# A change to a kernel

A Trainium2 kernel in raw Bass. Each change is traced through the code before it is run; then its result is given, and at the end why.

## The inputs

From the reference program:

~~~python
kernel_name = 'mk_adj_resnorm_d1_adj_r2_ba96ea'
_drawn_inputs = setup_inputs
def setup_inputs(seed: int=0):
    np.random.seed(seed)
    _w = jnp.asarray
    def _rec_inputs():
        import jax
        import jax.numpy as jnp
        _gk = jax.random.key(seed)
        x = 7.22e-05 + 1 * jax.random.normal(jax.random.fold_in(_gk, 1), (128, 64, 512), jnp.float32)
        _a = jax.random.bernoulli(jax.random.fold_in(_gk, 2), 0.0625, (64, 64))
        _a = jnp.logical_or(_a, jnp.eye(64, dtype=bool))
        _af = _a.astype(jnp.float32)
        adj = _af
        return (x, adj)
    x, adj = _rec_inputs()
    def _L0_gnn_setup():
        import jax, jax.numpy as jnp
        import numpy as np
        EPS = 1e-08
        def _row_stochastic_causal(A, causal_mask):
            A = A * causal_mask
            deg = jnp.maximum(A.sum(axis=-1, keepdims=True), EPS)
            return A / deg
        key = jax.random.key(seed)
        k = jax.random.split(key, 5)
        B, N, D = (4, 1024, 512)
        s = 1.0 / np.sqrt(D)
        h = jax.random.normal(k[0], (B, N, D), dtype=jnp.float32)
        W_lang = jax.random.normal(k[1], (D, D), dtype=jnp.float32) * s
        W_grav = jax.random.normal(k[2], (D, D), dtype=jnp.float32) * s
        W_V = jax.random.normal(k[3], (D, D), dtype=jnp.float32) * s
        W_O = jax.random.normal(k[4], (D, D), dtype=jnp.float32) * s
        causal_mask = jnp.tril(jnp.ones((N, N), dtype=jnp.float32))
        gate_logit = jnp.zeros((), jnp.float32)
        log_sigma = jnp.zeros((), jnp.float32)
        return {'h': h, 'causal_mask': causal_mask, 'W_lang': W_lang, 'W_grav': W_grav, 'W_V': W_V, 'W_O': W_O, 'gate_logit': gate_logit, 'log_sigma': log_sigma}
    _L0_gnn_all = _L0_gnn_setup()
    _L0_gnn_in = {k: v for k, v in _L0_gnn_all.items() if k in ('W_lang', 'W_grav', 'W_V', 'W_O', 'gate_logit', 'log_sigma')}
    del _L0_gnn_all
    return {'x': x, 'adj': adj, 'L0_gnn_W_lang': _L0_gnn_in['W_lang'], 'L0_gnn_W_grav': _L0_gnn_in['W_grav'], 'L0_gnn_W_V': _L0_gnn_in['W_V'], 'L0_gnn_W_O': _L0_gnn_in['W_O'], 'L0_gnn_gate_logit': _L0_gnn_in['gate_logit'], 'L0_gnn_log_sigma': _L0_gnn_in['log_sigma']}
def setup_inputs(seed=0):
    import zlib
    import numpy as np
    out = dict(_drawn_inputs(seed))
    spreads = {}
    factors = {}
    for name, (base, spread) in spreads.items():
        noise = np.random.default_rng([zlib.crc32(name.encode()), seed]).standard_normal(out[name].shape)
        drawn = base * np.exp(spread * noise) if base else spread * noise
        out[name] = jnp.asarray(drawn.astype(out[name].dtype))
    for name, factor in factors.items():
        out[name] = (out[name] * factor).astype(out[name].dtype)
    return out
~~~

## The kernel

This version passes the check below. Parts that the changes do not touch are left out, as marked.

~~~python
from contextlib import ExitStack
import concourse.bass as bass
from concourse import mybir
from concourse.alu_op_type import AluOpType as ALU
ACT = mybir.ActivationFunctionType
F32 = mybir.dt.float32
F32R = mybir.dt.float32r
AX_X = mybir.AxisListType.X
P = 128
EPS_DEG = 1e-8
EPS_LN = 1e-5
LANG, GRAV = 0, 1
def adj_resnorm(nc, x, adj, w_lang, w_grav, w_v, w_o, gate_logit, log_sigma, out):
    NGRAPH, N, D = x.shape
    DC = D // P
    TILES = 4
    ROWS = TILES * P
    GROUPS = NGRAPH * N // ROWS
    RING = 4
# ... lines 20 to 26 stand in the diff
    x_rows = x.rearrange("(g t a) n d -> g t (a n) d", t=TILES, a=2)
    out_rows = out.rearrange("(g t a) n d -> g t (a n) d", t=TILES, a=2)
    AHEAD = SETUP_JOBS
    def first_job(g):
        return AHEAD + OJOBS if isinstance(g, int) and g == 0 else g * JOBS + AHEAD
    def first_hi(g):
        return g * HI_JOBS + (SETUP_JOBS + TJOBS)
    with ExitStack() as ctx:
        def sb(name, shape, dt=F32):
            return ctx.enter_context(nc.sbuf_tensor(name, shape, dt))
        def sem(name):
            return ctx.enter_context(nc.semaphore(name))
        ring = [ctx.enter_context(nc.psum_tensor(f"ring{i}", [P, 512], F32)) for i in range(RING)]
        gram = ctx.enter_context(nc.psum_tensor("gram", [P, TILES, 2, P], F32))
        trans = ctx.enter_context(nc.psum_tensor("trans", [P, TILES, P], F32))
        spread_ps = ctx.enter_context(nc.psum_tensor("spread_ps", [P, TILES, 2, N], F32))
# ... lines 43 to 55 left out
        minus_half = sb("minus_half", [P, TILES])
        plus_half = sb("plus_half", [P, TILES])
        ln_eps = sb("ln_eps", [P, TILES])
        w_rows = [sb(f"w_rows{i}", [P, DC, D]) for i in range(4)]
        u_hi = sb("u_hi", [P, 2, DC, D], F32R)
        u_lo = sb("u_lo", [P, 2, DC, D], F32R)
        c_hi = sb("c_hi", [P, DC, D], F32R)
        c_lo = sb("c_lo", [P, DC, D], F32R)
        xs = [sb(f"x{i}", [P, TILES, D]) for i in range(2)]
        hT_hi = [sb(f"hT_hi{i}", [P, DC, ROWS], F32R) for i in range(2)]
        hT_lo = [sb(f"hT_lo{i}", [P, DC, ROWS], F32R) for i in range(2)]
        yT_hi = sb("yT_hi", [P, DC, 2, ROWS], F32R)
        yT_lo = sb("yT_lo", [P, DC, 2, ROWS], F32R)
        v_hi = sb("v_hi", [P, TILES, D], F32R)
        v_lo = sb("v_lo", [P, TILES, D], F32R)
        w_hi = [yT_hi[:, :, i, :] for i in range(2)] + [v_hi[:, :, :]]
        w_lo = [yT_lo[:, :, i, :] for i in range(2)] + [v_lo[:, :, :]]
        woT_hi, woT_lo = hT_hi[1], hT_lo[1]
        raw, sym, att, att_s = (w_rows[0][:, i, :].rearrange("p (t w m) -> p t w m", w=2, m=N) for i in range(DC))
        diag = w_rows[1][:, 0, :].rearrange("p (t w m) -> p t w m", w=2, m=N)
        lang0, dist, expd = (w_rows[1][:, 1, i * TILES * N:(i + 1) * TILES * N].rearrange("p (t m) -> p t m", m=N)
                             if i < 2 else
                             w_rows[1][:, 2, 0:TILES * N].rearrange("p (t m) -> p t m", m=N) for i in range(3))
# ... lines 79 to 87 left out
        deg = sb("deg", [P, TILES, 2])
        deg_r = sb("deg_r", [P, TILES, 2])
        factor = sb("factor", [P, TILES, 2])
# ... lines 91 to 101 stand in the diff
        w_hi_ready = sem("w_hi_ready")
        w_lo_ready = sem("w_lo_ready")
# ... lines 104 to 109 stand in the diff
        sigma_exp = sem("sigma_exp")
        ring_filled = sem("ring_filled")
        hi_written = sem("hi_written")
        ring_drained = sem("ring_drained")
        gram_filled = sem("gram_filled")
# ... lines 115 to 134 left out
        kT_hi_ready = sem("kT_hi_ready")
        kT_lo_ready = sem("kT_lo_ready")
        stats_ready = sem("stats_ready")
# ... lines 138 to 143 stand in the diff
        def own(a, graph, *index):
            return a[(slice(graph * N, (graph + 1) * N), *index, slice(graph * N, (graph + 1) * N))]
        def groups(eng, first, middle, last):
            first(0, 0)
            with eng.Fori(0, GROUPS // 2 - 1) as pair:
                middle(pair * 2 + 1, 1)
                middle(pair * 2 + 2, 0)
            last(GROUPS - 1, 1)
        block = ctx.enter_context(nc.Block())
        @block.sync
        def _(sp):
            for which, w in enumerate((w_lang, w_grav)):
                for e in range(DC):
                    sp.dma_start(w_rows[which][:, e, :], w[e * P:(e + 1) * P, :]).then_inc(w_loaded[which][e], 16)
            for t in range(TILES):
                sp.dma_start(xs[0][:, t, :], x_rows[0, t]).then_inc(x_loaded[0], 16)
            sp.dma_start(w_rows[3][:, :, :], w_o.rearrange("(c p) d -> p c d", p=P)).then_inc(wo_loaded, 16)
            sp.dma_start(w_rows[2][:, :, :], w_v.rearrange("(c p) d -> p c d", p=P)).then_inc(wv_loaded, 16)
            for t in range(TILES):
                sp.dma_start(xs[1][:, t, :], x_rows[1, t]).then_inc(x_loaded[1], 16)
            def load(g, par):
                for t in range(TILES):
# ... lines 166 to 181 stand in the diff
            pool.memset(ident[:, :], 0.0).then_inc(consts, 1)
            pool.memset(same_graph[:, :].bitcast(F32), 0.0).then_inc(consts, 1)
            pool.memset(kmat[:, :, :], 0.0).then_inc(consts, 1)
            pool.memset(minus_half[:, :], -0.5).then_inc(consts, 1)
            pool.memset(plus_half[:, :], 0.5).then_inc(consts, 1)
            pool.memset(ln_eps[:, :], EPS_LN).then_inc(consts, 1)
            pool.memset(least_sum[:, :, :], EPS_DEG).then_inc(consts, 1)
            pool.wait_ge(consts, 7)
            pool.affine_select(out=ident[:, :], in_=ident[:, :], compare_op=ALU.not_equal, fill=1.0,
                               base=0, pattern=[[-1, P]], channel_multiplier=1).then_inc(consts, 1)
# ... lines 192 to 199 left out
            pool.tensor_tensor(mask[:, :], adj_own[:, :], not_eye[:, :], ALU.mult).then_inc(consts, 1)
            pool.wait_ge(scalars, 8)
            def norms(g):
                pool.wait_ge(diag_ready, g * 2 + 2)
                pool.tensor_tensor(exp_bias[:, :], norm2[:, :, GRAV], exponent_scale[:, :],
                                   ALU.mult).then_inc(cols_ready, 1)
                pool.tensor_scalar(clamped[:, :], norm2[:, :, LANG], EPS_DEG * EPS_DEG, None,
                                   ALU.max).then_inc(clamp_ready, 1)
                pool.tensor_copy(cols[:, :, GRAV], norm2[:, :, GRAV]).then_inc(cols_ready, 1)
                pool.wait_ge(clamp_ready, g + 1)
                pool.tensor_tensor(cols[:, :, LANG], clamped[:, :], minus_half[:, :],
                                   ALU.pow).then_inc(cols_ready, 1)
                pool.tensor_tensor(norm[:, :], clamped[:, :], plus_half[:, :], ALU.pow).then_inc(norm_ready, 1)
# ... lines 213 to 249 stand in the diff
                            last = pe.matmul(u_banks[which][i][:, i * P:], w[a][:, e, i * P:(i + 1) * P], w[b][:, e, i * P:],
                                             start=(e == 0 and n == 0), stop=(e == DC - 1 and n == 2))
                        if e == DC - 1:
# ... lines 253 to 260 stand in the diff
                    last.then_inc(ring_filled, 1)
# ... lines 262 to 274 stand in the diff
                                            xs[par][:, t, c * P:(c + 1) * P], ident[:, :])
                    last.then_inc(ring_filled, 1)
            def z_job(job, k, par):
                which, j = divmod(k, DC)
                take(job + k)
                pairs = []
                for i in range(j + 1):
# ... lines 282 to 306 stand in the diff
                    last = pe.transpose(trans[:, t, :], raw[:, t, :, :].rearrange("p w m -> p (w m)"), ident[:, :])
                last.then_inc(rawT_filled, 1)
            def spread(g):
                pe.wait_ge(cols_d_ready, g * 2 + 2)
                for part in range(2):
                    last = pe.matmul(spread_ps[:, :, :, :].rearrange("p t w m -> p (t w m)"), same_graph[:, :],
                                     cols_d[:, part].rearrange("p t w m -> p (t w m)"),
                                     start=(part == 0), stop=(part == 1))
                last.then_inc(spread_filled, 1)
            def k_transposes(g):
                pe.wait_ge(k_ready, g * 2 + 2)
                for t in range(TILES):
                    last = pe.transpose(trans[:, t, :], kmat[:, t, :], ident[:, :])
                last.then_inc(kT_filled, 1)
            def out_jobs(job, off, g):
                pe.wait_ge(kT_lo_ready, g + 1)
                for t in range(TILES):
                    take(job + (off + t))
                    split3(ring[(off + t) % RING][:, :],
                           [(kT_hi[:, t, :], kT_lo[:, t, :], v_hi[:, t, :], v_lo[:, t, :])]).then_inc(ring_filled, 1)
            def turn(g, par, post=True, ahead=True):
                job = first_job(g)
                for k in range(ZJOBS):
                    z_job(job, k, par)
                grams(job, g, par, post)
                off = ZJOBS
# ... lines 333 to 357 stand in the diff
            def hi(job, dst, src, scale=1.0):
                act.wait_ge(ring_filled, job + 1)
                act.activation(dst, src, ACT.Copy, scale=scale).then_inc(hi_written, 1)
            def z_hi(job, k):
                which, j = divmod(k, DC)
                hi(job + k, yT_hi[:, j, which, :], ring[k % RING][:, :])
            def exps(g):
                act.wait_ge(dist_ready, g + 1)
                for t in range(TILES):
                    act.activation(expd[:, t, :], dist[:, t, :], ACT.Exp, bias=exp_bias[:, t:t + 1],
                                   scale=scal[:, 7:8]).then_inc(exp_ready, 1)
# ... lines 369 to 374 stand in the diff
            def turn(g, par, post=True, ahead=True):
                job = first_job(g)
                z_hi(job, 0)
# ... lines 378 to 386 stand in the diff
                for b in range(2):
                    act.wait_ge(gram_filled, g * 2 + (b + 1))
                    tiles = slice(2 * b, 2 * b + 2)
                    for a in range(2):
                        act.activation(raw[a * N:(a + 1) * N, tiles, :, :], own(gram, a, tiles, slice(0, 2)),
# ... lines 392 to 404 stand in the diff
                    act.activation(w_hi[which][:, e, :], w_rows[which][:, e, :], ACT.Copy).then_inc(w_hi_ready, 1)
# ... lines 406 to 432 stand in the diff
                dve.wait_ge(hi_written, count)
                dve.tensor_tensor(dst, src, hi_part.bitcast(F32), ALU.subtract).then_inc(ring_drained, 1)
            def z_lo(base, k):
                which, j = divmod(k, DC)
                lo(base + (k + 1), yT_lo[:, j, which, :], ring[k % RING][:, :], yT_hi[:, j, which, :])
            def symmetric(g):
                dve.wait_ge(diag_ready, g * 2 + 2)
                dve.wait_ge(rawT_filled, g + 1)
                for a in range(2):
                    rows = slice(a * N, (a + 1) * N)
                    for w in range(2):
                        dve.tensor_tensor(sym[rows, :, w, :], trans[w * N:(w + 1) * N, :, rows],
                                          raw[rows, :, w, :], ALU.add).then_inc(sym_ready, 1)
                dve.wait_ge(sym_ready, g * 4 + 4)
                dve.scalar_tensor_tensor(out=lang0[:, :, :], in0=sym[:, :, LANG, :], scalar=0.0,
                                         in1=over_tiles(mask), op0=ALU.max, op1=ALU.mult).then_inc(lang0_ready, 1)
            def diagonals(g):
                dve.wait_ge(raw_copied, g * 4 + 4)
                dve.scalar_tensor_tensor(out=diag[:, :, :, :].rearrange("p t w m -> p (t w) m"),
                                         in0=raw[:, :, :, :].rearrange("p t w m -> p (t w) m"), scalar=2.0,
                                         in1=ident_own[:, :].rearrange("p (t m) -> p t m", t=1)
                                         .to_broadcast([P, 2 * TILES, N]),
                                         op0=ALU.mult, op1=ALU.mult).then_inc(diag_ready, 1)
                dve.wait_ge(diag_ready, g * 2 + 1)
                dve.tensor_reduce(norm2[:, :, :], diag[:, :, :, :], AX_X, ALU.add).then_inc(diag_ready, 1)
            def columns(g):
                dve.wait_ge(cols_ready, g * 3 + 3)
                dve.tensor_copy(cols_r[:, 0], cols[:, :, :]).then_inc(cols_r_ready, 1)
                dve.wait_ge(cols_r_ready, g * 2 + 1)
                dve.tensor_tensor(cols_r[:, 1], cols[:, :, :], cols_r[:, 0].bitcast(F32),
                                  ALU.subtract).then_inc(cols_r_ready, 1)
                dve.wait_ge(cols_r_ready, g * 2 + 2)
                for part in range(2):
                    dve.tensor_tensor(cols_d[:, part].rearrange("p t w m -> p (t w) m"),
                                      ident_own[:, :].rearrange("p (t m) -> p t m", t=1)
                                      .to_broadcast([P, 2 * TILES, N]),
                                      cols_r[:, part].bitcast(F32).rearrange("p t (w m) -> p (t w) m", m=1)
                                      .to_broadcast([P, 2 * TILES, N]), ALU.mult).then_inc(cols_d_ready, 1)
            def distances(g):
                dve.wait_ge(spread_filled, g + 1)
                dve.scalar_tensor_tensor(out=dist[:, :, :], in0=sym[:, :, GRAV, :], scalar=-2.0,
                                         in1=spread_ps[:, :, GRAV, :], op0=ALU.mult,
                                         op1=ALU.add).then_inc(dist_ready, 1)
                dve.wait_ge(lang0_ready, g + 1)
                dve.tensor_tensor(att[:, :, LANG, :], lang0[:, :, :], spread_ps[:, :, LANG, :],
                                  ALU.mult).then_inc(lang_ready, 1)
            def gravity(g):
                dve.wait_ge(exp_ready, g * TILES + TILES)
                dve.scalar_tensor_tensor(out=att[:, :, GRAV, :], in0=expd[:, :, :], scalar=1.0,
                                         in1=over_tiles(mask), op0=ALU.min, op1=ALU.mult).then_inc(grav_ready, 1)
                dve.wait_ge(grav_ready, g + 1)
                dve.wait_ge(lang_ready, g + 1)
                dve.tensor_reduce(rowsum[:, :, :], att[:, :, :, :], AX_X, ALU.add).then_inc(sums_ready, 1)
                dve.wait_ge(norm_ready, g * 2 + 2)
                dve.wait_ge(sums_ready, g * 2 + 1)
                dve.tensor_tensor(deg[:, :, :], rowsum[:, :, :], least_sum[:, :, :], ALU.max).then_inc(sums_ready, 1)
                dve.wait_ge(sums_ready, g * 2 + 2)
                dve.reciprocal(deg_r[:, :, :], deg[:, :, :]).then_inc(factor_ready, 1)
                dve.wait_ge(factor_ready, g * 2 + 1)
                dve.tensor_tensor(factor[:, :, :], deg_r[:, :, :], w_pair[:, :, :],
                                  ALU.mult).then_inc(factor_ready, 1)
            def combine(g):
                dve.wait_ge(factor_ready, g * 2 + 2)
                dve.tensor_tensor(att_s[:, :, :, :].rearrange("p t w m -> p (t w) m"),
                                  att[:, :, :, :].rearrange("p t w m -> p (t w) m"),
                                  factor[:, :, :].rearrange("p t (w m) -> p (t w) m", m=1)
                                  .to_broadcast([P, 2 * TILES, N]), ALU.mult).then_inc(scaled_ready, 1)
                dve.wait_ge(scaled_ready, g + 1)
                for a in range(2):
                    rows = slice(a * N, (a + 1) * N)
                    dve.tensor_tensor(own(kmat, a, slice(0, TILES)), att_s[rows, :, LANG, :],
                                      att_s[rows, :, GRAV, :], ALU.add).then_inc(k_ready, 1)
            def kT_lo_part(g):
                dve.wait_ge(kT_hi_ready, g + 1)
                dve.tensor_tensor(kT_lo[:, :, :], trans[:, :, :], kT_hi[:, :, :].bitcast(F32),
# ... lines 508 to 527 stand in the diff
            def turn(g, par, post=True, ahead=True):
                job = first_job(g)
                base = first_hi(g)
                z_lo(base, 0)
                if post:
                    distances(g - 1)
                z_lo(base, 1)
                z_lo(base, 2)
                if post:
                    gravity(g - 1)
                z_lo(base, 3)
                if post:
                    combine(g - 1)
                for k in range(DC, ZJOBS):
                    z_lo(base, k)
# ... lines 543 to 584 stand in the diff
                    dve.tensor_tensor(w_lo[which][:, e, :], w_rows[which][:, e, :],
                                      w_hi[which][:, e, :].bitcast(F32), ALU.subtract).then_inc(w_lo_ready, 1)
            dve.wait_ge(consts, 8)
# ... lines 588 to 591 left out
            dve.tensor_scalar(scal[:, 4:5], scal[:, 2:3], 1.0, None, ALU.add).then_inc(scalars, 1)
            dve.tensor_tensor(scal[:, 6:7], scal[:, 3:4], scal[:, 3:4], ALU.mult).then_inc(scalars, 1)
# ... lines 594 to 597 left out
            dve.tensor_scalar(scal[:, 7:8], scal[:, 8:9], -0.5, None, ALU.mult).then_inc(scalars, 1)
            dve.tensor_copy(w_pair[:, :, 0], scal[:, 5:6].to_broadcast([P, TILES])).then_inc(scalars, 1)
            dve.wait_ge(scalars, 6)
            dve.tensor_scalar(w_pair[:, :, 1], w_pair[:, :, 0], -1.0, 1.0, ALU.mult, ALU.add).then_inc(scalars, 1)
# ... lines 602 to 611 stand in the diff
                    if i < DC - 1:
# ... lines 613 to 642 stand in the diff
    import numpy as _np
    import concourse.bacc as _bacc
# ... lines 645 to 659 left out
~~~

## The check

Each version is built for the chip and then run in the instruction-level simulator with its race detector on. The run must end, and the outputs must be finite and agree with the reference within bounds. A version can fail by a data race, a semaphore race, a deadlock, NaN or inf, wrong values, a read of memory that it has not written, or a refusal by the build. The simulator fills memory that was never written with NaN and refuses most reads of bytes that still belong to an earlier tile.

## Change 1, to the kernel above

~~~diff
--- before.py
+++ after.py
@@ -20,7 +20,7 @@
     ZJOBS, VJOBS, TJOBS, OJOBS = 2 * DC, TILES, DC, TILES
     JOBS = ZJOBS + VJOBS + TJOBS + OJOBS
     HI_JOBS = ZJOBS + VJOBS + TJOBS
-    U_JOB, WOT_JOB, XT0_JOB, C_JOB = 0, 2 * DC, 3 * DC, 3 * DC + TJOBS
+    U_JOB, WOT_JOB, XT0_JOB, C_JOB = (0, 2 * DC + TJOBS), DC, 2 * DC, 3 * DC + TJOBS
     SETUP_JOBS = 2 * DC + DC + DC
     assert ROWS == 512 and P == 2 * N and D == 512 and JOBS % RING == 0 and SETUP_JOBS % RING == 0
     assert GROUPS % 2 == 0 and GROUPS >= 4
@@ -91,11 +91,13 @@
         kmat = sb("kmat", [P, TILES, P])
         kT_hi = sb("kT_hi", [P, TILES, P], F32R)
         kT_lo = sb("kT_lo", [P, TILES, P], F32R)
-        res = sb("res", [P, TILES, D])
+        res = w_rows[2:4]
         stats = sb("stats", [P, TILES, 6])
         moments = sb("moments", [P, TILES, 2])
         var_eps = sb("var_eps", [P, TILES])
+        minus_mean = sb("minus_mean", [P, TILES])
         rstd = sb("rstd", [P, TILES])
+        shift = sb("shift", [P, TILES])
         w_loaded = [[sem(f"w_loaded{i}_{e}") for e in range(DC)] for i in range(2)]
         wv_loaded = sem("wv_loaded")
         wo_loaded = sem("wo_loaded")
@@ -104,6 +106,7 @@
         small_loaded = sem("small_loaded")
         x_loaded = [sem(f"x_loaded{i}") for i in range(2)]
         out_stored = sem("out_stored")
+        warm_up_ready = sem("warm_up_ready")
         consts = sem("consts")
         own_ready = sem("own_ready")
         scalars = sem("scalars")
@@ -138,6 +141,7 @@
         moments_ready = sem("moments_ready")
         var_ready = sem("var_ready")
         rstd_ready = sem("rstd_ready")
+        shift_ready = sem("shift_ready")
         out_ready = sem("out_ready")
         def over_tiles(a):
             return a[:, :].rearrange("p (t m) -> p t m", t=1).to_broadcast([P, TILES, N])
@@ -166,16 +170,16 @@
                     sp.wait_ge(ring_drained, first_job(g) + (ZJOBS + t + 1))
                     src = x_rows[bass.ds(g + 1, 1), t].rearrange("g p d -> (g p) d")
                     sp.dma_start(xs[1 - par][:, t, :], src).then_inc(x_loaded[1 - par], 16)
-            def store(g):
+            def store(g, par):
                 for t in range(TILES):
                     sp.wait_ge(out_ready, g * TILES + (t + 1))
                     dst = out_rows[bass.ds(g, 1), t].rearrange("g p d -> (g p) d")
-                    sp.dma_start(dst, res[:, t, :]).then_inc(out_stored, 16)
+                    sp.dma_start(dst, res[par][:, t, :]).then_inc(out_stored, 16)
             def turn(g, par):
                 load(g, par)
-                store(g - 1)
-            groups(sp, lambda g, par: None, turn, lambda g, par: store(g - 1))
-            store(GROUPS - 1)
+                store(g - 1, 1 - par)
+            groups(sp, lambda g, par: None, turn, lambda g, par: store(g - 1, 1 - par))
+            store(GROUPS - 1, 1)
             sp.wait_ge(out_stored, 16 * TILES * GROUPS)
         @block.gpsimd
         def _(pool):
@@ -213,37 +217,47 @@
                 pool.wait_ge(norm_ready, g * 2 + 1)
                 pool.tensor_tensor(least_sum[:, :, LANG], norm[:, :], least_sum[:, :, GRAV],
                                    ALU.mult).then_inc(norm_ready, 1)
-            def deviations(g):
-                pool.wait_ge(moments_ready, g * TILES + TILES)
-                pool.tensor_tensor(var_eps[:, :], moments[:, :, 1], ln_eps[:, :], ALU.add).then_inc(var_ready, 1)
-                pool.wait_ge(var_ready, g + 1)
-                pool.tensor_tensor(rstd[:, :], var_eps[:, :], minus_half[:, :], ALU.pow).then_inc(rstd_ready, 1)
+            def deviations(count, n, tiles):
+                pool.wait_ge(moments_ready, count)
+                pool.tensor_tensor(var_eps[:, tiles], moments[:, tiles, 1], ln_eps[:, tiles],
+                                   ALU.add).then_inc(var_ready, 1)
+                pool.tensor_scalar(minus_mean[:, tiles], moments[:, tiles, 0], -1.0, None,
+                                   ALU.mult).then_inc(var_ready, 1)
+                pool.wait_ge(var_ready, n * 2 + 2)
+                pool.tensor_tensor(rstd[:, tiles], var_eps[:, tiles], minus_half[:, tiles],
+                                   ALU.pow).then_inc(rstd_ready, 1)
+                pool.wait_ge(rstd_ready, n + 1)
+                pool.tensor_tensor(shift[:, tiles], minus_mean[:, tiles], rstd[:, tiles],
+                                   ALU.mult).then_inc(shift_ready, 1)
             def turn(g, par):
+                deviations(g * TILES, g - 1, slice(0, TILES))
                 norms(g)
-                deviations(g - 1)
-            groups(pool, lambda g, par: norms(g), turn, turn)
+            def last_turn(g, par):
+                norms(g)
+                deviations(g * TILES, g - 1, slice(0, TILES))
+            groups(pool, lambda g, par: norms(g), turn, last_turn)
+            pool.wait_ge(out_ready, (GROUPS - 1) * TILES)
             for t in range(TILES):
-                pool.wait_ge(moments_ready, (GROUPS - 1) * TILES + t + 1)
-                pool.tensor_tensor(var_eps[:, t:t + 1], moments[:, t, 1:2], ln_eps[:, t:t + 1],
-                                   ALU.add).then_inc(var_ready, 1)
-                pool.wait_ge(var_ready, GROUPS + t)
-                pool.tensor_tensor(rstd[:, t:t + 1], var_eps[:, t:t + 1], minus_half[:, t:t + 1],
-                                   ALU.pow).then_inc(rstd_ready, 1)
+                deviations((GROUPS - 1) * TILES + t + 1, GROUPS - 1 + t, slice(t, t + 1))
         @block.tensor
         def _(pe):
             def take(job):
                 if not (isinstance(job, int) and job < RING):
                     pe.wait_ge(ring_drained, job - (RING - 1))
-            def split3(psum, pairs):
+            def split3(psum, pairs, first=True, final=True):
                 n = 0
                 for a_hi, a_lo, b_hi, b_lo in pairs:
                     for a, b in ((a_hi, b_hi), (a_hi, b_lo), (a_lo, b_hi)):
                         n += 1
-                        last = pe.matmul(psum, a, b, start=(n == 1), stop=(n == 3 * len(pairs)))
+                        last = pe.matmul(psum, a, b, start=(first and n == 1), stop=(final and n == 3 * len(pairs)))
                 return last
-            def set_up_u(which):
+            def warm_up(n):
+                pe.wait_ge(warm_up_ready, 1)
+                for _ in range(n):
+                    pe.matmul(gram[:, 0, :, :], hT_hi[1][:, 0, 0:P], hT_hi[1][:, 0, 0:2 * P], start=True, stop=True)
+            def set_up_u(which, chunks):
                 w = (w_hi[which], w_lo[which])
-                for e in range(DC):
+                for e in chunks:
                     pe.wait_ge(w_lo_ready, which * DC + e + 1)
                     for i in range(DC):
                         for n, (a, b) in enumerate(((0, 0), (0, 1), (1, 0))):
@@ -253,8 +267,8 @@
                             last.then_inc(ring_filled, 1)
             def set_up_woT():
                 pe.wait_ge(wo_loaded, 16)
-                pe.wait_ge(ring_drained, DC)
                 for f in range(DC):
+                    take(WOT_JOB + f)
                     for e in range(DC):
                         last = pe.transpose(ring[f][:, e * P:(e + 1) * P],
                                             w_rows[3][:, e, f * P:(f + 1) * P], ident[:, :])
@@ -262,13 +276,13 @@
             def set_up_c():
                 pe.wait_ge(w_lo_ready, 3 * DC)
                 for i in range(DC):
-                    take(C_JOB + i)
+                    pe.wait_ge(ring_drained, XT0_JOB + i + 1)
                     rows = slice(i * P, (i + 1) * P)
                     split3(ring[i][:, :], [(w_hi[2][:, f, rows], w_lo[2][:, f, rows], woT_hi[:, f, :], woT_lo[:, f, :])
                                            for f in range(DC)]).then_inc(ring_filled, 1)
-            def x_transposes(job, off, g, par):
+            def x_transposes(job, off, g, par, chunks):
                 pe.wait_ge(x_loaded[par], g * (8 * TILES) + 8 * TILES * (2 - par))
-                for c in range(DC):
+                for c in chunks:
                     take(job + (off + c))
                     for t in range(TILES):
                         last = pe.transpose(ring[(off + c) % RING][:, t * P:(t + 1) * P],
@@ -282,25 +296,34 @@
                     pairs.append((u_hi[:, which, i, j * P:(j + 1) * P], u_lo[:, which, i, j * P:(j + 1) * P],
                                   hT_hi[par][:, i, :], hT_lo[par][:, i, :]))
                 split3(ring[k % RING][:, :], pairs).then_inc(ring_filled, 1)
+            def v_part(off, t, par, chunks):
+                tile = slice(t * P, (t + 1) * P)
+                return split3(ring[off % RING][:, :],
+                              [(hT_hi[par][:, c, tile], hT_lo[par][:, c, tile], c_hi[:, c, :], c_lo[:, c, :])
+                               for c in chunks], first=(chunks[0] == 0), final=(chunks[-1] == DC - 1))
             def v_job(job, off, t, par):
                 take(job + off)
+                v_part(off, t, par, range(DC)).then_inc(ring_filled, 1)
+            def gram_part(t, par, chunks):
                 tile = slice(t * P, (t + 1) * P)
-                split3(ring[off % RING][:, :],
-                       [(hT_hi[par][:, c, tile], hT_lo[par][:, c, tile], c_hi[:, c, :], c_lo[:, c, :])
-                        for c in range(DC)]).then_inc(ring_filled, 1)
+                for c in chunks:
+                    for n, (a, b) in enumerate(((hT_hi, yT_hi), (hT_hi, yT_lo), (hT_lo, yT_hi))):
+                        last = pe.matmul(gram[:, t, :, :], a[par][:, c, tile], b[:, c, :, tile],
+                                         start=(c == 0 and n == 0), stop=(c == DC - 1 and n == 2))
+                return last
             def grams(job, g, par, post):
-                for t in range(TILES):
-                    tile = slice(t * P, (t + 1) * P)
-                    for c in range(DC):
-                        if t == 0 and c == DC - 1 and post:
-                            k_transposes(g - 1)
-                        if t == 0:
-                            pe.wait_ge(ring_drained, job + (DC + 1 + c))
-                        for n, (a, b) in enumerate(((hT_hi, yT_hi), (hT_hi, yT_lo), (hT_lo, yT_hi))):
-                            last = pe.matmul(gram[:, t, :, :], a[par][:, c, tile], b[:, c, :, tile],
-                                             start=(c == 0 and n == 0), stop=(c == DC - 1 and n == 2))
-                    if t % 2:
-                        last.then_inc(gram_filled, 1)
+                early = range(DC - 1)
+                for c in early:
+                    pe.wait_ge(ring_drained, job + (DC + 1 + c))
+                    gram_part(0, par, (c,))
+                gram_part(2, par, early)
+                if post:
+                    k_transposes(g - 1)
+                pe.wait_ge(ring_drained, job + ZJOBS)
+                gram_part(0, par, (DC - 1,))
+                gram_part(1, par, range(DC)).then_inc(gram_filled, 1)
+                gram_part(2, par, (DC - 1,))
+                gram_part(3, par, range(DC)).then_inc(gram_filled, 1)
             def raw_transposes(g):
                 pe.wait_ge(raw_copied, g * 4 + 4)
                 for t in range(TILES):
@@ -333,25 +356,35 @@
                 if post:
                     out_jobs(job, off, g - 1)
                     off += OJOBS
-                v_job(job, off, 0, par)
-                raw_transposes(g)
-                v_job(job, off + 1, 1, par)
-                if not ahead:
+                if ahead:
+                    v_job(job, off, 0, par)
+                    raw_transposes(g)
+                    for t in range(1, TILES):
+                        v_job(job, off + t, t, par)
+                    x_transposes(job, off + VJOBS, g + 1, 1 - par, range(DC - 1))
                     spread(g)
-                v_job(job, off + 2, 2, par)
-                v_job(job, off + 3, 3, par)
-                if ahead:
-                    x_transposes(job, off + VJOBS, g + 1, 1 - par)
+                    x_transposes(job, off + VJOBS, g + 1, 1 - par, (DC - 1,))
+                else:
+                    raw_transposes(g)
+                    v_job(job, off, 0, par)
+                    v_job(job, off + 1, 1, par)
                     spread(g)
+                    v_job(job, off + 2, 2, par)
+                    take(job + (off + 3))
+                    v_part(off + 3, 3, par, range(DC // 2))
+                    k_transposes(g)
+                    v_part(off + 3, 3, par, range(DC // 2, DC)).then_inc(ring_filled, 1)
+            warm_up(16)
+            set_up_u(LANG, range(DC))
+            set_up_u(GRAV, range(DC // 2))
             pe.wait_ge(consts, 8)
-            set_up_u(LANG)
-            set_up_u(GRAV)
             set_up_woT()
-            x_transposes(XT0_JOB, 0, 0, 0)
+            set_up_u(GRAV, range(DC // 2, DC - 1))
+            x_transposes(XT0_JOB, 0, 0, 0, range(DC))
+            set_up_u(GRAV, (DC - 1,))
             set_up_c()
             pe.wait_ge(own_ready, 4)
             groups(pe, lambda g, par: turn(g, par, post=False), turn, lambda g, par: turn(g, par, ahead=False))
-            k_transposes(GROUPS - 1)
             out_jobs(GROUPS * JOBS + (AHEAD - TJOBS), 0, GROUPS - 1)
         @block.scalar
         def _(act):
@@ -369,6 +402,10 @@
             def kT_hi_part(g):
                 act.wait_ge(kT_filled, g + 1)
                 act.activation(kT_hi[:, :, :], trans[:, :, :], ACT.Copy).then_inc(kT_hi_ready, 1)
+            def normalise_tile(count, t, par):
+                act.wait_ge(shift_ready, count)
+                act.activation(res[par][:, t, :], res[par][:, t, :], ACT.Identity, bias=shift[:, t:t + 1],
+                               scale=rstd[:, t:t + 1]).then_inc(out_ready, 1)
             def v_his(job, off, tiles):
                 for t in tiles:
                     hi(job + (off + t), v_hi[:, t, :], ring[(off + t) % RING][:, :])
@@ -378,9 +415,7 @@
                 z_hi(job, 1)
                 if post:
                     exps(g - 1)
-                z_hi(job, 2)
-                z_hi(job, 3)
-                for k in range(DC, ZJOBS):
+                for k in range(2, ZJOBS):
                     z_hi(job, k)
                 if post:
                     kT_hi_part(g - 1)
@@ -392,13 +427,26 @@
                                        ACT.Copy).then_inc(raw_copied, 1)
                 off = ZJOBS + (OJOBS if post else 0)
                 if ahead:
-                    v_his(job, off, range(TILES))
+                    if post:
+                        v_his(job, off, (0, 1))
+                        for t in (0, 1):
+                            normalise_tile(g, t, 1 - par)
+                        v_his(job, off, (2,))
+                        for t in (2, 3):
+                            normalise_tile(g, t, 1 - par)
+                        v_his(job, off, (3,))
+                    else:
+                        v_his(job, off, range(TILES))
                     for c in range(DC):
                         hi(job + (off + VJOBS + c), hT_hi[1 - par][:, c, :], ring[(off + c) % RING][:, :])
                 else:
                     v_his(job, off, (0, 1))
                     exps(g)
-                    v_his(job, off, (2, 3))
+                    v_his(job, off, (2,))
+                    kT_hi_part(g)
+                    v_his(job, off, (3,))
+                    for t in range(TILES):
+                        normalise_tile(g, t, 1 - par)
             for which in range(2):
                 for e in range(DC):
                     act.wait_ge(w_loaded[which][e], 16)
@@ -406,27 +454,29 @@
             act.wait_ge(small_loaded, 64)
             act.activation(scal[:, 2:3], scal[:, 0:1], ACT.Exp, scale=-1.0).then_inc(sigma_exp, 1)
             act.activation(scal[:, 3:4], scal[:, 1:2], ACT.Exp).then_inc(sigma_exp, 1)
-            for which in range(2):
+            def u_his(which):
                 for i in range(DC):
                     bank = u_banks[which][i]
-                    act.wait_ge(ring_filled, U_JOB + which * DC + i + 1)
+                    act.wait_ge(ring_filled, U_JOB[which] + i + 1)
                     a = act.activation(u_hi[:, which, i, i * P:(i + 1) * P], bank[:, i * P:(i + 1) * P],
                                        ACT.Copy, scale=0.5)
                     if i < DC - 1:
                         a = act.activation(u_hi[:, which, i, (i + 1) * P:], bank[:, (i + 1) * P:], ACT.Copy)
                     a.then_inc(hi_written, 1)
-                if which == LANG:
-                    act.wait_ge(wv_loaded, 16)
-                    for e in range(DC):
-                        act.activation(w_hi[2][:, e, :], w_rows[2][:, e, :], ACT.Copy).then_inc(w_hi_ready, 1)
+            u_his(LANG)
             for f in range(DC):
                 hi(WOT_JOB + f, woT_hi[:, f, :], ring[f][:, :])
+            act.wait_ge(wv_loaded, 16)
+            for e in range(DC):
+                act.activation(w_hi[2][:, e, :], w_rows[2][:, e, :], ACT.Copy).then_inc(w_hi_ready, 1)
             for c in range(DC):
                 hi(XT0_JOB + c, hT_hi[0][:, c, :], ring[c][:, :])
+            u_his(GRAV)
             for i in range(DC):
                 hi(C_JOB + i, c_hi[:, i, :], ring[i][:, :])
             groups(act, lambda g, par: turn(g, par, post=False), turn, lambda g, par: turn(g, par, ahead=False))
-            kT_hi_part(GROUPS - 1)
+            for t in range(TILES):
+                normalise_tile(GROUPS + t, t, 1)
         @block.vector
         def _(dve):
             def lo(count, dst, src, hi_part):
@@ -508,20 +558,13 @@
                                   ALU.subtract).then_inc(kT_lo_ready, 1)
             def residual_tile(job, off, t, par):
                 dve.wait_ge(ring_filled, job + (off + t + 1))
-                dve.tensor_tensor(res[:, t, :], ring[(off + t) % RING][:, :], xs[par][:, t, :],
+                dve.tensor_tensor(res[par][:, t, :], ring[(off + t) % RING][:, :], xs[par][:, t, :],
                                   ALU.add).then_inc(ring_drained, 1)
-            def statistics_tile(job, off, t):
+            def statistics_tile(job, off, t, par):
                 dve.wait_ge(ring_drained, job + (off + t + 1))
-                dve.bn_stats(stats[:, t, :], res[:, t, :]).then_inc(stats_ready, 1)
+                dve.bn_stats(stats[:, t, :], res[par][:, t, :]).then_inc(stats_ready, 1)
             def aggregate_tile(t):
                 dve.bn_aggr(moments[:, t, :], stats[:, t, :]).then_inc(moments_ready, 1)
-            def normalise_tile(t):
-                dve.tensor_scalar(res[:, t, :], res[:, t, :], moments[:, t, 0:1], rstd[:, t:t + 1],
-                                  ALU.subtract, ALU.mult).then_inc(out_ready, 1)
-            def normalise(g):
-                dve.wait_ge(rstd_ready, g + 1)
-                for t in range(TILES):
-                    normalise_tile(t)
             def v_los(base, off, tiles):
                 for t in tiles:
                     lo(base + (ZJOBS + t + 1), v_lo[:, t, :], ring[(off + t) % RING][:, :], v_hi[:, t, :])
@@ -543,42 +586,49 @@
                 off = ZJOBS
                 if post:
                     kT_lo_part(g - 1)
-                    if not isinstance(g, int) or g > 1:
-                        dve.wait_ge(out_stored, g * (16 * TILES) - 16 * TILES)
-                    for t in range(TILES):
-                        residual_tile(job, off, t, 1 - par)
                     if ahead:
+                        if par == 0:
+                            dve.wait_ge(out_stored, (g - 1) * (16 * TILES))
                         for t in range(TILES):
-                            statistics_tile(job, off, t)
+                            residual_tile(job, off, t, 1 - par)
+                        for t in range(TILES):
+                            statistics_tile(job, off, t, 1 - par)
                         dve.wait_ge(stats_ready, g * TILES)
+                        for t in range(TILES):
+                            aggregate_tile(t)
                     off += OJOBS
-                diagonals(g)
-                if post and ahead:
-                    for t in range(TILES):
-                        aggregate_tile(t)
-                v_los(base, off, (0,))
-                symmetric(g)
-                v_los(base, off, (1,))
-                columns(g)
                 if ahead:
+                    diagonals(g)
+                    v_los(base, off, (0,))
+                    symmetric(g)
+                    v_los(base, off, (1,))
+                    columns(g)
                     v_los(base, off, (2, 3))
                     for c in range(DC):
                         lo(base + (ZJOBS + VJOBS + c + 1), hT_lo[1 - par][:, c, :], ring[(off + c) % RING][:, :],
                            hT_hi[1 - par][:, c, :])
-                    if post:
-                        normalise(g - 1)
                 else:
+                    diagonals(g)
                     for t in range(TILES):
-                        statistics_tile(job, off - OJOBS, t)
+                        residual_tile(job, off - OJOBS, t, 1 - par)
+                    columns(g)
+                    symmetric(g)
+                    v_los(base, off, (0,))
+                    distances(g)
+                    v_los(base, off, (1,))
+                    for t in (0, 1):
+                        statistics_tile(job, off - OJOBS, t, 1 - par)
+                    gravity(g)
+                    combine(g)
+                    v_los(base, off, (2,))
+                    for t in (2, 3):
+                        statistics_tile(job, off - OJOBS, t, 1 - par)
                     dve.wait_ge(stats_ready, g * TILES)
                     for t in range(TILES):
                         aggregate_tile(t)
-                    distances(g)
-                    v_los(base, off, (2,))
-                    gravity(g)
-                    combine(g)
+                    kT_lo_part(g)
                     v_los(base, off, (3,))
-                    normalise(g - 1)
+            dve.memset(hT_hi[1][:, 0, 0:2 * P].bitcast(F32), 0.0).then_inc(warm_up_ready, 1)
             for which in range(2):
                 for e in range(DC):
                     dve.wait_ge(w_hi_ready, which * DC + e + 1)
@@ -602,10 +652,10 @@
             dve.wait_ge(scalars, 7)
             dve.tensor_copy(exponent_scale[:, :], scal[:, 7:8].to_broadcast([P, TILES])).then_inc(scalars, 1)
             dve.wait_ge(consts, 10)
-            for which in range(2):
+            def u_los(which):
                 for i in range(DC):
                     bank = u_banks[which][i]
-                    dve.wait_ge(hi_written, U_JOB + which * DC + i + 1)
+                    dve.wait_ge(hi_written, U_JOB[which] + i + 1)
                     d = dve.scalar_tensor_tensor(
                         out=u_lo[:, which, i, i * P:(i + 1) * P], in0=bank[:, i * P:(i + 1) * P], scalar=0.5,
                         in1=u_hi[:, which, i, i * P:(i + 1) * P].bitcast(F32), op0=ALU.mult, op1=ALU.subtract)
@@ -613,30 +663,27 @@
                         d = dve.tensor_tensor(u_lo[:, which, i, (i + 1) * P:], bank[:, (i + 1) * P:],
                                               u_hi[:, which, i, (i + 1) * P:].bitcast(F32), ALU.subtract)
                     d.then_inc(ring_drained, 1)
-                if which == LANG:
-                    for e in range(DC):
-                        dve.wait_ge(w_hi_ready, 2 * DC + e + 1)
-                        dve.tensor_tensor(w_lo[2][:, e, :], w_rows[2][:, e, :], w_hi[2][:, e, :].bitcast(F32),
-                                          ALU.subtract).then_inc(w_lo_ready, 1)
+            u_los(LANG)
             for f in range(DC):
                 lo(WOT_JOB + f + 1, woT_lo[:, f, :], ring[f][:, :], woT_hi[:, f, :])
+            for e in range(DC):
+                dve.wait_ge(w_hi_ready, 2 * DC + e + 1)
+                dve.tensor_tensor(w_lo[2][:, e, :], w_rows[2][:, e, :], w_hi[2][:, e, :].bitcast(F32),
+                                  ALU.subtract).then_inc(w_lo_ready, 1)
             for c in range(DC):
                 lo(XT0_JOB + c + 1, hT_lo[0][:, c, :], ring[c][:, :], hT_hi[0][:, c, :])
+            u_los(GRAV)
             for i in range(DC):
                 lo(C_JOB + i + 1, c_lo[:, i, :], ring[i][:, :], c_hi[:, i, :])
             groups(dve, lambda g, par: turn(g, par, post=False), turn, lambda g, par: turn(g, par, ahead=False))
-            kT_lo_part(GROUPS - 1)
-            dve.wait_ge(out_stored, (GROUPS - 1) * 16 * TILES)
+            dve.wait_ge(out_stored, (GROUPS - 2) * 16 * TILES)
+            dve.wait_ge(var_ready, (GROUPS - 1) * 2)
+            last_job = GROUPS * JOBS + (AHEAD - TJOBS)
             for t in range(TILES):
-                residual_tile(GROUPS * JOBS + (AHEAD - TJOBS), 0, t, 1)
-                statistics_tile(GROUPS * JOBS + (AHEAD - TJOBS), 0, t)
+                residual_tile(last_job, 0, t, 1)
+                statistics_tile(last_job, 0, t, 1)
                 dve.wait_ge(stats_ready, (GROUPS - 1) * TILES + t + 1)
                 aggregate_tile(t)
-                if t > 0:
-                    dve.wait_ge(rstd_ready, GROUPS - 1 + t)
-                    normalise_tile(t - 1)
-            dve.wait_ge(rstd_ready, GROUPS - 1 + TILES)
-            normalise_tile(TILES - 1)
 _INS = ['x', 'adj', 'L0_gnn_W_lang', 'L0_gnn_W_grav', 'L0_gnn_W_V', 'L0_gnn_W_O',
         'L0_gnn_gate_logit', 'L0_gnn_log_sigma']
 def kernel(**inputs):
~~~

### Trace

1. The diff in order.
- Job constants: U_JOB (0,12), WOT 4, XT0 8, C 16.
- `res` aliases w_rows[2:4]; small minus_mean and shift are added.
- New semaphores: warm_up_ready, shift_ready.
- SP: `store(g, par)` reads res[par].
- Pool: deviations gains minus_mean and shift, with new turn order and tail.
- PE: warm_up; chunked set_up_u, x_transposes, v and gram parts; `set_up_c` waits differently; spread and k_transposes move.
- ACT: normalise_tile moves here; set-up and last turn are reordered.
- DVE: residual and statistics use res[par]; out_stored waits are thinned; set-up, last turn and tail are reordered.

2. Constants: DC=TILES=RING=4, GROUPS=128*64/512=16, JOBS=20, HI_JOBS=16, AHEAD=16. The set-up ring_filled order on PE is LANG 1-4, woT 5-8, x 9-12, GRAV 13-16, C 17-20. ACT's hi_written and DVE's ring_drained follow the same order. first_job(0)=20 and first_hi(0)=20 continue it. Group 15 starts at 316; 8+4+4 jobs lead to 332, which equals `GROUPS * JOBS + (AHEAD - TJOBS)`.

3. Is each set-up bank free? woT f waits for drained 1+f, which is LANG i=f. x c waits for 5+c, which is woT. C waits `XT0_JOB + i + 1` = 9+i, the x drain of ring[i]; 9 also covers all woT_lo writes. The u_banks lines are left out. The old woT wait of DC drains fits LANG in the ring, and the four remaining banks (gram two, trans, spread_ps) fit GRAV. GRAV's accumulation stays open across woT and x jobs, but those start groups in ring banks, so the zero-region rule in the Trainium skill's PSUM page does no harm. z job 20 waits for drained 17, past every u part.

4. Warm-up: DVE memsets hT_hi[1][:,0,0:256] and increments warm_up_ready; PE waits for 1, reads it and writes gram tile 0. ACT rewrites those bytes as woT_hi only after ring_filled 5, later on PE. GRAV's own start clears the gram bank. The moving operand is [P,256] against an output of [P,2,128]: counts agree, and no printed line shows whether the builder compares shapes. same_graph is likewise memset through a bitcast.

5. Does `res` overwrite live weights? Group 0's residual in turn 1 writes w_rows[2]; its readers were w_hi[2] on ACT, waited through w_hi_ready, and DVE itself. Group 1's residual writes w_rows[3], read by the woT transposes, whose ring_filled DVE has passed. Lines 79-87 are left out, so another alias there cannot be judged.

6. Gram order: tile 0 gets c=0..2, tile 2 gets c=0..2 in the other bank, then tile 0 closes before tile 1 starts, and tile 2 closes before tile 3 starts. No start clears an open group in its own bank. `k_transposes(g - 1)` writes trans after k_ready, and combine precedes z_lo 4. The added first/final flags on v_part make one group around a transpose into trans, a different bank.

7. Last turn, g=15, for a cycle. PE: out jobs, raw transposes, v0, v1, spread, v2, half v3, k transposes, rest. DVE: diagonals, residuals, columns, symmetric, lo v0, distances, lo v1, statistics of tiles 0 and 1, gravity, combine, lo v2, statistics of tiles 2 and 3, aggregates, kT_lo, lo v3. ACT: v0, v1, exps, v2, kT_hi, v3, normalise. Spread needs only columns; exps need distances, after spread; k transposes need combine; kT_lo needs kT_hi. v3's take needs drained job+12, the residuals. No cycle.

8. Moments and shift reuse. Middle turn g: pool runs deviations(g-1) then norms(g). DVE overwrites moments in turn g+1, after `columns(g)` waited for cols_ready, which follows deviations on pool. In the tail `dve.wait_ge(var_ready, (GROUPS - 1) * 2)` is 30, both moment reads of group 14. Pool rewrites shift only after out_ready 60. In middle turns moments_ready follows kT_hi, later on ACT than the earlier normalise. Counts: shift_ready n+1 = g in turn g, and 16+t in the tail, match ACT.

9. Reuse of res in the loop. Turn g=2 (par 0) waits out_stored 64; group 1's stores cannot be issued, since its residual comes after this wait. So all 64 come from group 0, an exact total. Turn 3 writes res[0], last used by group 0: covered by turn 2. Turn 14 waits 13*64=832, groups 0..12 exactly; turn 15 writes res[0], last used by group 12: covered.

10. Tail: `dve.wait_ge(out_stored, (GROUPS - 2) * 16 * TILES)` is 896, meant as groups 0..13, before residual 15 writes res[1], still being read by group 13's stores. Can other increments meet it? Group 14's stores need out_ready 57..60, from ACT's normalise in the last turn, which needs moments_ready 60 from DVE's aggregates before kT_lo and lo v3. No DVE wait holds those stores back until 896 is reached, so they may be in flight already.

11. Is group 13's completion ordered before group 14's issue? SP's store waits only out_ready. DVE's last out_stored wait was 832, and turn 15 has none. ACT and pool never wait on out_stored. So 896 can be filled by part of group 13's 64 and part of group 14's. The Trainium skill's DMA page says DMAs of one issuing engine do not complete in FIFO order, and that two in-flight DMAs sharing one semaphore can satisfy an intermediate count before the earlier has finished. Nothing closes this. The old tail waited 15*64, with exactly 15 groups issued, and was exact.

12. Consequence: the wait does not prove that group 13's store has finished reading res[1] before `residual_tile(last_job, 0, t, 1)` writes it. Actual timing probably has group 13 landed, so values stay right; the ambiguous wait is the primary fault and the write-after-read hazard follows from it.

13. Weighing: set-up counts, aliases, gram order and last-turn waits hold. The surviving fault is the final 896 wait on a semaphore that group 14's stores may also raise, most naturally reported as a semaphore race, less likely as a data race on res[1]. Smaller doubts are the warm-up operand shape and the unseen alias lines. The forecast is a semaphore race.

Verdict before the run: it fails with a semaphore race (chance of passing: 27 in 100).

### Result

The version failed with a semaphore race.

~~~text
SemaphoreRace: SP (I-222) increments semaphore 115:out_stored from 896 to 912 and is not ordered after DVE (I-2561)'s wait for it >= 896, which can be met by SP (I-194) (incremented it to 848), SP (I-202) (incremented it to 864), SP (I-210) (incremented it to 880), SP (I-218) (incremented it to 896) and also by SP (I-202) (incremented it to 864), SP (I-210) (incremented it to 880), SP (I-218) (incremented it to 896) and this update: on hardware the wait may pass after either.
~~~

## Trying a fix

Steps 10 and 11 found it: DVE I-2561 is the tail wait for 896. SP I-194 to I-218 are group 13's increments, 848 to 896; I-222, to 912, is group 14's first. The 896 wait must precede the aggregates that release group 14's stores.

~~~diff
--- before.py
+++ after.py
@@ -624,4 +624,5 @@
                     for t in (2, 3):
                         statistics_tile(job, off - OJOBS, t, 1 - par)
+                    dve.wait_ge(out_stored, (g - 1) * (16 * TILES))
                     dve.wait_ge(stats_ready, g * TILES)
                     for t in range(TILES):
@@ -677,5 +678,4 @@
                 lo(C_JOB + i + 1, c_lo[:, i, :], ring[i][:, :], c_hi[:, i, :])
             groups(dve, lambda g, par: turn(g, par, post=False), turn, lambda g, par: turn(g, par, ahead=False))
-            dve.wait_ge(out_stored, (GROUPS - 2) * 16 * TILES)
             dve.wait_ge(var_ready, (GROUPS - 1) * 2)
             last_job = GROUPS * JOBS + (AHEAD - TJOBS)
~~~

At g = 15 the moved wait still asks for 896. Group 14's increments need moments_ready 60, then shift_ready and out_ready, so all are ordered after it; the tail residual follows on DVE. Group 13's stores need only turn 14's normalise, so no cycle appears. The loop's waits are exact already. The remaining risk is a tail fault hidden behind the first, though the var_ready and out_ready counts there recount correctly. Chance of passing: 88 in 100.

The patched version passed the check.

The pass confirms that the count is exact once the wait precedes the aggregates; the patched version was not run on a chip. It cures the fault and keeps the two `res` buffers. DVE now waits before `aggregate_tile`, earlier than `res[1]` needs. "must precede" is too strong: SP could instead wait for 896 before it issues group 14's stores, or the tail could wait for 960. "need only turn 14's normalise" leaves out that SP runs `load(g, par)` first, which waits for `ring_drained`; that normalise already needs those drains.

## Why change 1 failed

An increment that a wait did not count is safe when it is ordered after the wait, or after the increments that the wait counted. Group 14's stores were ordered after neither; completion out of issue order is the Trainium skill's DMA page's rule. Before the change, every `out_stored` wait asked for the total of the groups that could have been issued. On a chip, DVE could overwrite `res[1]` under an unfinished store; how often is not run.

The trace in hindsight. The forecast was right, and steps 10 and 11 decided it. Step 12's "Actual timing probably has group 13 landed" was a guess; the message shows it for the simulated run, not for a chip.

Steps 3 and 5 leaned on left-out lines (`u_banks` and lines 79-87). The patched version passed with the same set-up, aliases and warm-up, so the check accepts the operand shape that step 4 doubted and shows no fault from the aliases of step 5; on a chip these are not run.

To carry over. When a buffer becomes two and a DMA-completion wait is relaxed by one group, compare the waited count with every store that may already be issued there. If it is below that total and the later stores are not ordered after the counted increments, the wait does not identify the older group's stores. Place it where the count equals the total that can have been issued, raise it to that total, or order the later stores after the wait or after the counted increments.
